# A change to a kernel

A Trainium2 kernel in Tile for eight cores. Each change is traced through the code before it is run; then its result is given, and at the end why.

## The inputs

From the reference program:

~~~python
kernel_name = 'mk_seq_preln_d1_jaxref_r8_e00280'
~~~

The reference program's inputs, by name, type and shape, before any split over the cores:

~~~text
L0_attn_x: bfloat16 [4, 1024, 128]
L0_attn_w_qkv: bfloat16 [128, 384]
L0_attn_b_qkv: bfloat16 [384]
L0_attn_w_out: bfloat16 [128, 128]
L0_attn_b_out: bfloat16 [128]
L0_attn_w1_rpe: bfloat16 [1, 32]
L0_attn_b1_rpe: bfloat16 [32]
L0_attn_w2_rpe: bfloat16 [32, 16]
L0_attn_b2_rpe: bfloat16 [16]
L0_ffn_router_w: bfloat16 [8, 128]
L0_ffn_w_gate: bfloat16 [8, 128, 256]
L0_ffn_w_up: bfloat16 [8, 128, 256]
L0_ffn_w_down: bfloat16 [8, 256, 128]
~~~

## The kernel

This version passes the check below.

~~~python
import contextlib
import numpy as np
import concourse.bass as bass
from concourse import mybir
F32 = mybir.dt.float32
BF16 = mybir.dt.bfloat16
U32 = mybir.dt.uint32
ACT = mybir.ActivationFunctionType
ALU = mybir.AluOpType
ET = mybir.EngineType
H = 16
TR = 896
NW = 640
def input_shard_spec():
    return {"L0_attn_x": (("core_a", "core_b"), None, None)}
def _bf16(a):
    import ml_dtypes
    return np.asarray(a, np.float32).astype(ml_dtypes.bfloat16)
def _consts(nc):
    def grp(off):
        r = np.concatenate([np.arange(NW) + off, np.arange(NW) + 512 + off]).astype(np.float32)
        rel = (np.sign(r) * np.log1p(np.abs(r))).astype(np.float32)
        return np.repeat(rel.reshape(2, 1, NW), 32, axis=1).reshape(64, NW)
    relc = np.concatenate([grp(-511), grp(-1023), grp(1)], axis=0)
    hm = np.zeros((128, 16), np.float32)
    for h in range(H):
        hm[8 * h : 8 * h + 8, h] = 1.0 / np.sqrt(8.0)
    pack = np.concatenate(
        [np.eye(128, dtype=np.float32), hm, np.tile(np.arange(8, dtype=np.float32), (128, 1))], axis=1
    )
    return (
        nc.inline_tensor(np.ascontiguousarray(relc), name="relc"),
        nc.inline_tensor(np.ascontiguousarray(pack), name="cpack"),
        nc.inline_tensor(_bf16(np.concatenate([np.eye(128), np.eye(128)[::-1]], axis=1)), name="identb"),
    )
def _rep(ap, n):
    return bass.AP(ap.tensor, ap.offset, [[0, n]] + [list(d) for d in ap.ap])
def kernel(tc, ins, outs):
    nc = tc.nc
    out = outs[0]
    x = ins["L0_attn_x"]
    relc_d, cpack_d, identb_d = _consts(nc)
    eg_d = [nc.dram_tensor("eg0", [32, NW], BF16), nc.dram_tensor("eg1", [32, NW], BF16)]
    with contextlib.ExitStack() as es:
        cst = es.enter_context(tc.tile_pool(name="cst", bufs=1))
        wk = es.enter_context(tc.tile_pool(name="wk", bufs=3))
        pp = es.enter_context(tc.tile_pool(name="pp", bufs=8))
        pq = es.enter_context(tc.tile_pool(name="pq", bufs=3))
        ps = es.enter_context(tc.tile_pool(name="ps", bufs=2, space=bass.MemoryType.PSUM))
        pm = es.enter_context(tc.tile_pool(name="pm", bufs=2, space=bass.MemoryType.PSUM))
        po = es.enter_context(tc.tile_pool(name="po", bufs=1, space=bass.MemoryType.PSUM))
        es.enter_context(tc.manual_schedule(engines={ET.PE, ET.Activation, ET.DVE, ET.Pool, ET.SP}))
        def psS(dtype=F32):
            return ps.tile([128, 1024 if dtype == F32 else 2048], dtype, tag="S", name="S")
        def psM(dtype=F32):
            return pm.tile([128, 512 if dtype == F32 else 1024], dtype, tag="M", name="M")
        def ct(shape, dtype, name):
            return cst.tile(shape, dtype, name=name)
        relo = ct([64, NW], F32, "relo")
        relt = ct([128, NW], F32, "relt")
        xt = ct([128, 8, 128], BF16, "xt")
        nc.sync.dma_start(out=relo[:], in_=relc_d[0:64, :])
        pid = nc.sync.partition_id()
        half = pid % 2
        t0 = half * 512
        nc.sync.dma_start(out=xt[:, 0, :], in_=x[0, bass.ds(t0, 128), :])
        nc.sync.dma_start(
            out=xt[:, 1:4, :], in_=x[0, bass.ds(t0 + 128, 384), :].rearrange("(n p) c -> p n c", p=128)
        )
        nc.sync.dma_start(
            out=xt[:, 4:8, :], in_=x[0, bass.ds(512 - t0, 512), :].rearrange("(n p) c -> p n c", p=128)
        )
        nc.sync.dma_start(out=relt[64:128, :], in_=relc_d[bass.ds(half * 64 + 64, 64), :])
        w1c = ct([128, 1], BF16, "w1c")
        b1c = ct([128, 1], BF16, "b1c")
        w2c = ct([128, 16], BF16, "w2c")
        b2c = ct([32, 1], BF16, "b2c")
        wqkv = ct([128, 384], BF16, "wqkv")
        identbj = ct([128, 256], BF16, "identb_s")
        bqk = ct([128, 3], BF16, "bqk")
        nc.scalar.dma_start(out=w1c[:], in_=_rep(ins["L0_attn_w1_rpe"].rearrange("o h -> h o"), 4))
        nc.scalar.dma_start(out=b1c[:], in_=_rep(ins["L0_attn_b1_rpe"].rearrange("(h o) -> h o", o=1), 4))
        warm = ct([1, 2], F32, "warm")
        warm2 = ct([1, 2], F32, "warm2")
        nc.vector.memset(warm[:], 0.5)
        nc.scalar.activation(out=warm2[:], in_=warm[:], func=ACT.Exp)
        nc.scalar.dma_start(out=wqkv[:], in_=ins["L0_attn_w_qkv"][:, :])
        nc.scalar.dma_start(out=identbj[:], in_=identb_d[:, :])
        nc.scalar.dma_start(out=bqk[:], in_=ins["L0_attn_b_qkv"].rearrange("(k p) -> p k", p=128))
        identb = identbj[:, 0:128]
        identj = identbj[:, 128:256]
        warmp = ct([1, 2], F32, "warmp")
        nc.gpsimd.tensor_tensor(out=warmp[:], in0=warm[:], in1=warm[:], op=ALU.pow)
        nc.gpsimd.dma_start(out=w2c[:], in_=_rep(ins["L0_attn_w2_rpe"][:, :], 4))
        nc.gpsimd.dma_start(out=b2c[:], in_=_rep(ins["L0_attn_b2_rpe"].rearrange("(h o) -> h o", o=1), 2))
        nhalf = ct([128, 8], F32, "nhalf")
        nc.vector.memset(nhalf[:], -0.5)
        ones1 = ct([1, 128], BF16, "ones1")
        nc.vector.memset(ones1[:], 1.0)
        w2b = ct([128, 2, 16], F32, "w2b")
        nc.vector.memset(w2b[:], 0.0)
        vaug = ct([128, 8, H, 9], BF16, "vaug")
        nc.vector.memset(vaug[:], 1.0)
        w1f = ct([128, 1], F32, "w1f")
        b1f = ct([128, 1], F32, "b1f")
        b2f = ct([32, 1], F32, "b2f")
        nc.vector.tensor_copy(out=w1f[:], in_=w1c[:])
        nc.vector.tensor_copy(out=b1f[:], in_=b1c[:])
        for c in range(4):
            s = slice(32 * c, 32 * c + 32)
            nc.vector.tensor_copy(out=w2b[s, c % 2, :], in_=w2c[s, :])
        nc.vector.tensor_copy(out=b2f[:], in_=b2c[:])
        hid = ct([128, NW], F32, "hid")
        egs = [ct([32, NW], BF16, "egs0"), ct([32, NW], BF16, "egs1")]
        tab = [ct([128, H, TR], BF16, "tab0"), ct([128, H, TR], BF16, "tab1")]
        def bias_hid(reg, rel):
            s = slice(64 * reg, 64 * reg + 64)
            nc.scalar.activation(out=hid[s, :], in_=rel, func=ACT.Relu, scale=w1f[s, :], bias=b1f[s, :])
        def bias_mm(reg):
            s = slice(64 * reg, 64 * reg + 64)
            f = psS()
            for a, b in ((0, 512), (512, NW)):
                nc.tensor.matmul(
                    out=f[0:32, a:b],
                    lhsT=w2b[s].rearrange("p a b -> p (a b)"),
                    rhs=hid[s, a:b],
                    start=True,
                    stop=True,
                )
            return f
        def bias_exp(reg, f):
            nc.scalar.activation(out=egs[reg][:], in_=f[0:32, 0:NW], func=ACT.Exp, bias=b2f[:])
            nc.sync.dma_start(out=eg_d[reg][:, :], in_=egs[reg][:])
        def table(reg, c0, c1):
            g = c0 // 512
            src = eg_d[reg][16 * g : 16 * g + 16, c0 - 512 * g : c1 - 512 * g]
            src = bass.AP(src.tensor, src.offset, [[1, 128]] + [list(d) for d in src.ap])
            nc.sync.dma_start(out=tab[reg][:, :, c0:c1], in_=src)
        st = ct([128, 8, 6], F32, "st")
        mv = ct([128, 8, 2], F32, "mv")
        ve = ct([128, 8], F32, "ve")
        rstd = ct([128, 8], F32, "rstd")
        xn = ct([128, 8, 128], BF16, "xn")
        xnT = ct([128, 1024], BF16, "xnT")
        def ln_stats(a, b):
            for n in range(a, b):
                nc.vector.bn_stats(out=st[:, n, :], in_=xt[:, n, :])
                nc.vector.bn_aggr(out=mv[:, n, :], in_=st[:, n, :])
            nc.vector.tensor_scalar(
                out=ve[:, a:b], in0=mv[:, a:b, 1], scalar1=1e-5, scalar2=None, op0=ALU.add
            )
            nc.gpsimd.tensor_tensor(out=rstd[:, a:b], in0=ve[:, a:b], in1=nhalf[:, a:b], op=ALU.pow)
        def ln_apply(a, b):
            for n in range(a, b):
                nc.vector.tensor_scalar(
                    out=xn[:, n, :],
                    in0=xt[:, n, :],
                    scalar1=mv[:, n, 0:1],
                    scalar2=rstd[:, n : n + 1],
                    op0=ALU.subtract,
                    op1=ALU.mult,
                )
        def ln_transpose(a, b):
            tp = psM(BF16)
            for n in range(a, b):
                nc.tensor.transpose(out=tp[:, 128 * (n - a) : 128 * (n - a) + 128], in_=xn[:, n, :], identity=identj)
            return tp
        KT = ct([128, 1024], BF16, "KT")
        qT = ct([128, 512], BF16, "qT")
        qexp = ct([128, 4, H, 128], BF16, "qexp")
        bf = ct([128, 1], F32, "bf")
        def mm_k(ps_, a, b):
            nc.tensor.matmul(out=ps_, lhsT=wqkv[:, 128:256], rhs=xnT[:, 128 * a : 128 * b], start=True, stop=True)
        def mm_q(ps_, a, b):
            nc.tensor.matmul(out=ps_, lhsT=wqkv[:, 0:128], rhs=xnT[:, 128 * a : 128 * b], start=True, stop=True)
        def mm_v(ps_, a, b):
            for n in range(a, b):
                nc.tensor.matmul(
                    out=ps_[:, 128 * (n - a) : 128 * (n - a) + 128],
                    lhsT=xnT[:, 128 * n : 128 * n + 128],
                    rhs=wqkv[:, 256:384],
                    start=True,
                    stop=True,
                )
        def ev_q(ps_, a, b):
            n = b - a
            nc.scalar.activation(
                out=qT[:, 128 * a : 128 * b].rearrange("p (n c) -> p n c", n=n),
                in_=ps_.rearrange("p (n c) -> p n c", n=n)[:, :, ::-1],
                func=ACT.Identity,
                bias=bf[:],
            )
        def ev_v(ps_, a, b):
            nc.scalar.copy(
                out=vaug[:, a:b, :, 0:8].rearrange("p n h d -> p (n h) d"),
                in_=ps_.rearrange("p (m d) -> p m d", d=8),
            )
        def q_mask(h, a, b):
            nc.vector.tensor_scalar(
                out=qexp[:, a:b, h, :],
                in0=qT[:, 128 * a : 128 * b].rearrange("p (n c) -> p n c", n=b - a),
                scalar1=hmask[:, h : h + 1],
                scalar2=None,
                op0=ALU.mult,
            )
        O_tiles = {}
        P_tiles = {}
        pend_mul, pend_av = [], []
        n_mul = [0]
        def kb_of(kp_, k):
            return (3, 7)[kp_ // 2] - 2 * (kp_ % 2) - k
        def unit_qk(qt, kp_, k, o):
            S = psS()
            kb = kb_of(kp_, k)
            for i in range(2):
                nc.tensor.matmul(
                    out=S[:, 512 * i : 512 * i + 512],
                    lhsT=KT[:, 128 * kb : 128 * kb + 128],
                    rhs=qexp[:, qt, 8 * o + 4 * i : 8 * o + 4 * i + 4, :],
                    start=True,
                    stop=True,
                )
            return S
        def unit_exp(qt, kp_, k, o, S):
            key = (qt, kp_, o)
            if key not in P_tiles:
                P_tiles[key] = [pp.tile([128, 2, 8, 128], BF16, tag="P", name="P"), 0]
            e = P_tiles[key]
            nc.scalar.activation(out=e[0][:, k], in_=S[:], func=ACT.Exp)
            e[1] += 1
            if e[1] == 2:
                pend_mul.append((key, P_tiles.pop(key)[0]))
        def do_mul():
            key, P = pend_mul.pop(0)
            qt, kp_, o = key
            P2 = pq.tile([128, 2, 8, 128], BF16, tag="P2", name="P2")
            c0 = 128 * (qt + 2 * (kp_ % 2))
            nc.vector.tensor_tensor(
                out=P2[:],
                in0=P[:],
                in1=tab[kp_ // 2][:, 8 * o : 8 * o + 8, c0 : c0 + 256].rearrange("p h (k c) -> p k h c", k=2),
                op=ALU.mult,
            )
            pend_av.append((key, P2))
        av_count = {}
        def do_av():
            (qt, kp_, o), P2 = pend_av.pop(0)
            if qt not in O_tiles:
                O_tiles[qt] = po.tile([128, H, 9], F32, tag="O", name="O")
                av_count[qt] = 0
            O = O_tiles[qt]
            for k in range(2):
                for hh in range(8):
                    h = 8 * o + hh
                    nc.tensor.matmul(
                        out=O[:, h, :],
                        lhsT=P2[:, k, hh, :],
                        rhs=vaug[:, kb_of(kp_, k), h, :],
                        start=(av_count[qt] == 0 and k == 0 and hh == 0),
                        stop=(av_count[qt] >= 6 and k == 1),
                        skip_group_check=True,
                    )
            av_count[qt] += 1
            if av_count[qt] == 8:
                gens.append(post(qt, post_norm(qt)))
        def post_norm(qt):
            O = O_tiles.pop(qt)
            rec = wk.tile([128, H], F32, name="rec")
            nc.vector.reciprocal(out=rec[:], in_=O[:, :, 8])
            on = wk.tile([128, H, 8], BF16, name="on")
            nc.vector.tensor_tensor(
                out=on[:],
                in0=O[:, :, 0:8],
                in1=rec[:].rearrange("p (h o) -> p h o", o=1).to_broadcast([128, H, 8]),
                op=ALU.mult,
            )
            return on
        def post(qt, on):
            t1 = psM(BF16)
            nc.tensor.transpose(out=t1[:, 0:128], in_=on[:].rearrange("p h d -> p (h d)"), identity=identb)
            yield
            onT = wk.tile([128, 128], BF16, name="onT")
            nc.vector.tensor_copy(out=onT[:], in_=t1[:, 0:128])
            yield
            yp = psM()
            nc.tensor.matmul(out=yp[:, 0:128], lhsT=onT[:], rhs=wout[:], start=True, stop=False)
            nc.tensor.matmul(out=yp[:, 0:128], lhsT=ones1[:], rhs=brow2[:, 0, :], start=False, stop=False)
            nc.tensor.matmul(out=yp[:, 0:128], lhsT=ones1[:], rhs=brow2[:, 1, :], start=False, stop=True)
            yield
            x2 = wk.tile([128, 128], F32, name="x2")
            nc.vector.tensor_tensor(out=x2[:], in0=yp[:, 0:128], in1=xt[:, qt, :], op=ALU.add)
            st2 = wk.tile([128, 6], F32, name="st2")
            mv2 = wk.tile([128, 2], F32, name="mv2")
            nc.vector.bn_stats(out=st2[:], in_=x2[:])
            nc.vector.bn_aggr(out=mv2[:], in_=st2[:])
            rs2 = wk.tile([128, 1], F32, name="rs2")
            ve2 = wk.tile([128, 1], F32, name="ve2")
            nc.gpsimd.tensor_scalar(out=ve2[:], in0=mv2[:, 1:2], scalar1=1e-5, scalar2=None, op0=ALU.add)
            nc.gpsimd.tensor_tensor(out=rs2[:], in0=ve2[:], in1=nhalf[:, 0:1], op=ALU.pow)
            yield
            yield
            xn2 = wk.tile([128, 128], F32, name="xn2")
            nc.vector.tensor_scalar(
                out=xn2[:], in0=x2[:], scalar1=mv2[:, 0:1], scalar2=rs2[:], op0=ALU.subtract, op1=ALU.mult
            )
            yield
            t2 = psM()
            nc.tensor.transpose(out=t2[:, 0:128], in_=xn2[:], identity=identf)
            yield
            xTf = wk.tile([128, 128], F32, name="xTf")
            xTb = wk.tile([128, 128], BF16, name="xTb")
            nc.vector.tensor_copy(out=xTf[:], in_=t2[:, 0:128])
            nc.gpsimd.tensor_copy(out=xTb[:], in_=xTf[:])
            yield
            lp = psM()
            nc.tensor.matmul(out=lp[:, 0:8], lhsT=xTf[:], rhs=rwf[:], start=True, stop=True)
            yield
            lg = wk.tile([128, 8], F32, name="lg")
            nc.vector.tensor_copy(out=lg[:], in_=lp[:, 0:8])
            mx = wk.tile([128, 8], F32, name="mx")
            ix = wk.tile([128, 8], U32, name="ix")
            nc.vector.max(out=mx[:], in_=lg[:])
            nc.vector.max_index(out=ix[:], in_max=mx[:], in_values=lg[:])
            yield
            th2 = wk.tile([128, 2], F32, name="th2")
            nc.scalar.activation(out=th2[:], in_=mx[:, 0:2], func=ACT.Tanh, scale=0.5)
            ixf = wk.tile([128, 2], F32, name="ixf")
            nc.gpsimd.tensor_copy(out=ixf[:], in_=ix[:, 0:2])
            yield
            yield
            sg = wk.tile([128, 2], F32, name="sg")
            sm = wk.tile([128, 1], F32, name="sm")
            nc.vector.tensor_scalar(
                out=sg[:], in0=th2[:], scalar1=1.0, scalar2=2e-10, op0=ALU.add, op1=ALU.add, accum_out=sm[:]
            )
            nc.vector.reciprocal(out=sm[:], in_=sm[:])
            ve = nc.gpsimd if qt < 3 else nc.vector
            ve.tensor_scalar(out=sg[:], in0=sg[:], scalar1=sm[:], scalar2=0.5, op0=ALU.mult, op1=ALU.mult)
            e0 = wk.tile([128, 8], F32, name="e0")
            e1 = wk.tile([128, 8], F32, name="e1")
            ge = wk.tile([128, 8], BF16, name="ge")
            ve.tensor_scalar(
                out=e0[:], in0=iota8, scalar1=ixf[:, 0:1], scalar2=sg[:, 0:1], op0=ALU.is_equal, op1=ALU.mult
            )
            ve.tensor_scalar(
                out=e1[:], in0=iota8, scalar1=ixf[:, 1:2], scalar2=sg[:, 1:2], op0=ALU.is_equal, op1=ALU.mult
            )
            ve.tensor_tensor(out=ge[:], in0=e0[:], in1=e1[:], op=ALU.add)
            yield
            if qt < 3:
                yield
            yield
            xg = wk.tile([128, 8, 128], BF16, name="xg")
            gbs = []
            for half_ in range(2):
                gb = psM()
                gbs.append(gb)
                for i in range(4):
                    e = 4 * half_ + i
                    nc.tensor.matmul(
                        out=gb[:, 128 * i : 128 * i + 128],
                        lhsT=ge[:, e : e + 1].to_broadcast([128, 128]),
                        rhs=identb,
                        start=True,
                        stop=True,
                    )
            yield
            for half_ in range(2):
                nc.vector.tensor_tensor(
                    out=xg[:, 4 * half_ : 4 * half_ + 4, :],
                    in0=gbs[half_][:].rearrange("p (e t) -> p e t", e=4),
                    in1=xTb[:].rearrange("p (o t) -> p o t", o=1).to_broadcast([128, 4, 128]),
                    op=ALU.mult,
                )
            yield
            Y = po.tile([128, 128], F32, tag="Y", name="Y")
            gus, ths, hts = {}, {}, {}
            for j in range(10):
                if j - 1 in gus:
                    gu, th = gus.pop(j - 1), ths.pop(j - 1)
                    ag = wk.tile([128, 256], BF16, name="ag")
                    nc.vector.scalar_tensor_tensor(
                        out=ag[:], in0=th[:], scalar=1.0, in1=gu[:, 0:256], op0=ALU.add, op1=ALU.mult
                    )
                    hT = wk.tile([128, 2, 128], BF16, name="hT")
                    nc.vector.tensor_tensor(
                        out=hT[:].rearrange("p a t -> p (a t)"), in0=ag[:], in1=gu[:, 256:512], op=ALU.mult
                    )
                    hts[j - 1] = hT
                if j < 8:
                    gu = psM()
                    for k in range(2):
                        nc.tensor.matmul(
                            out=gu[:, 128 * k : 128 * k + 128],
                            lhsT=wg[:, j, 128 * k : 128 * k + 128],
                            rhs=xTb[:],
                            start=True,
                            stop=True,
                        )
                    for k in range(2):
                        nc.tensor.matmul(
                            out=gu[:, 256 + 128 * k : 256 + 128 * k + 128],
                            lhsT=wu[:, j, 128 * k : 128 * k + 128],
                            rhs=xg[:, j, :],
                            start=True,
                            stop=True,
                        )
                    th = wk.tile([128, 256], BF16, name="th")
                    nc.scalar.activation(out=th[:], in_=gu[:, 0:256], func=ACT.Tanh, scale=0.5)
                    gus[j], ths[j] = gu, th
                yield
                for e in list(hts) if j >= 9 else [j - 2]:
                    if e not in hts:
                        continue
                    hT = hts.pop(e)
                    for k in range(2):
                        nc.tensor.matmul(
                            out=Y[:],
                            lhsT=hT[:, k, :],
                            rhs=wd[:, e, k, :],
                            start=(e == 0 and k == 0),
                            stop=(e == 7 and k == 1),
                        )
                yield
            nc.vector.tensor_tensor(out=yall[:, qt, :], in0=Y[:], in1=x2[:], op=ALU.add)
            yield
        bias_hid(0, relo[:])
        ln_stats(0, 1)
        ln_stats(1, 4)
        cpack = ct([128, 152], F32, "cpack_s")
        nc.gpsimd.dma_start(out=cpack[:], in_=cpack_d[:, :])
        identf = cpack[:, 0:128]
        hmask = cpack[:, 128:144]
        iota8 = cpack[:, 144:152]
        f0 = bias_mm(0)
        bias_exp(0, f0)
        table(0, 256, 512)
        table(0, 0, 256)
        ln_apply(0, 1)
        tpa = ln_transpose(0, 1)
        nc.vector.tensor_copy(out=bf[:], in_=bqk[:, 0:1])
        nc.vector.tensor_copy(out=xnT[:, 0:128], in_=tpa[:, 0:128])
        qa = psM()
        mm_q(qa[:, 0:128], 0, 1)
        mm_k(qa[:, 128:256], 0, 1)
        mm_v(qa[:, 256:384], 0, 1)
        ev_q(qa[:, 0:128], 0, 1)
        nc.scalar.copy(out=KT[:, 0:128], in_=qa[:, 128:256])
        ln_apply(1, 4)
        ev_v(qa[:, 256:384], 0, 1)
        tpb = ln_transpose(1, 4)
        for h in range(8):
            q_mask(h, 0, 1)
        nc.vector.tensor_copy(out=xnT[:, 128:512], in_=tpb[:, 0:384])
        u_order = [(0, 1, 1, 0), (0, 1, 1, 1), (0, 1, 0, 0), (0, 1, 0, 1)]
        for qt in range(4):
            for kp_ in (1, 0, 2, 3) if qt == 0 else range(4):
                for o in range(2):
                    for k in range(2):
                        if (qt, kp_, k, o) not in u_order:
                            u_order.append((qt, kp_, k, o))
        wout = ct([128, 128], BF16, "wout")
        bout = ct([1, 128], BF16, "bout")
        rwb = ct([128, 8], BF16, "rwb")
        wg = ct([128, 8, 256], BF16, "wg")
        wu = ct([128, 8, 256], BF16, "wu")
        wd = ct([128, 8, 2, 128], BF16, "wd")
        brow = ct([1, 128], F32, "brow")
        brow2 = ct([1, 2, 128], BF16, "brow2")
        rwf = ct([128, 8], F32, "rwf")
        def prologue_rest():
            kb_ = psM()
            mm_k(kb_[:, 0:384], 1, 4)
            for h in range(8, 16):
                q_mask(h, 0, 1)
            nc.vector.tensor_copy(out=KT[:, 128:512], in_=kb_[:, 0:384])
            yield
            vb = psM()
            mm_v(vb[:, 0:384], 1, 4)
            ln_stats(4, 8)
            ev_v(vb[:, 0:384], 1, 4)
            nc.gpsimd.dma_start(out=wout[:], in_=ins["L0_attn_w_out"][:, :])
            yield
            bias_hid(1, relt[64:128, :])
            qb = psM()
            mm_q(qb[:, 0:384], 1, 4)
            ev_q(qb[:, 0:384], 1, 4)
            ln_apply(4, 8)
            yield
            tpc = ln_transpose(4, 8)
            nc.vector.tensor_copy(out=xnT[:, 512:1024], in_=tpc[:, 0:512])
            yield
            f1 = bias_mm(1)
            bias_exp(1, f1)
            table(1, 256, 512)
            table(1, 0, 256)
            nc.gpsimd.dma_start(out=bout[:], in_=ins["L0_attn_b_out"].rearrange("(o c) -> o c", o=1))
            nc.gpsimd.dma_start(out=rwb[:], in_=ins["L0_ffn_router_w"].rearrange("e d -> d e"))
            yield
            kc = psM()
            mm_k(kc[:], 4, 8)
            nc.vector.tensor_copy(out=KT[:, 512:1024], in_=kc[:])
            vc = psM()
            mm_v(vc[:], 4, 8)
            ev_v(vc[:], 4, 8)
            nc.sync.dma_start(out=wg[:], in_=ins["L0_ffn_w_gate"].rearrange("e d h -> d e h"))
            nc.sync.dma_start(out=wu[:], in_=ins["L0_ffn_w_up"].rearrange("e d h -> d e h"))
            nc.sync.dma_start(out=wd[:], in_=ins["L0_ffn_w_down"].rearrange("e (k p) d -> p e k d", p=128))
            for r in range(2):
                table(r, 512, 640)
            for r in range(2):
                table(r, 640, 768)
            for r in range(2):
                table(r, 768, 896)
            yield
            br = psM()
            nc.tensor.matmul(out=br[0:1, 0:128], lhsT=bqk[:, 2:3], rhs=wout[:], start=True, stop=False)
            nc.tensor.matmul(out=br[0:1, 0:128], lhsT=ones1[:, 0:1], rhs=bout[:], start=False, stop=True)
            nc.vector.tensor_copy(out=brow[:], in_=br[0:1, 0:128])
            nc.vector.tensor_copy(out=brow2[:, 0, :], in_=brow[:])
            nc.vector.tensor_tensor(out=brow2[:, 1, :], in0=brow[:], in1=brow2[:, 0, :], op=ALU.subtract)
            nc.vector.tensor_copy(out=rwf[:], in_=rwb[:])
            yield
            for h in range(16):
                q_mask(h, 1, 4)
                if h % 4 == 3:
                    yield
        yall = ct([128, 4, 128], BF16, "yall")
        gens = []
        def step():
            for g_ in list(gens):
                try:
                    next(g_)
                except StopIteration:
                    gens.remove(g_)
        N = len(u_order)
        pro = prologue_rest()
        S_next = unit_qk(*u_order[0])
        for n in range(N):
            next(pro, None)
            unit_exp(*u_order[n], S_next)
            step()
            if n + 1 < N:
                S_next = unit_qk(*u_order[n + 1])
            if pend_mul and n >= 8 and (len(pend_mul) > 1 or n % 2 == 0):
                do_mul()
            if len(pend_av) > 1:
                do_av()
            step()
        while pend_mul:
            do_mul()
            step()
        while pend_av:
            do_av()
        while gens:
            step()
        every = cst.tile([128, 8, 512], BF16, name="every")
        with tc.collective(replica_groups=[list(range(8))], shared_outs=[every[:]], sems=1) as cc:
            (recv,) = cc.sems
            inc = cc.remote_dma_broadcast_einops(
                every[:], yall[:].rearrange("p n c -> p (n c)"), remote_sem=recv, repeat="R p f -> S p R f"
            )
            cc.wait_inc(recv, inc, acquire=[every[:]])
        of = out.rearrange("b t c -> (b t) c").rearrange("(r q p) c -> p r q c", r=8, p=128)
        nc.sync.dma_start(out=of[:, 0:4], in_=every[:, 0:4, :].rearrange("p r (q c) -> p r q c", q=4))
        nc.scalar.dma_start(out=of[:, 4:8], in_=every[:, 4:8, :].rearrange("p r (q c) -> p r q c", q=4))
~~~

## The check

Each version is built for the chip and then run in the instruction-level simulator with its race detector on. The run must end, and the outputs must be finite and agree with the reference within bounds. A version can fail by a data race, a semaphore race, a deadlock, NaN or inf, wrong values, a read of memory that it has not written, or a refusal by the build. The simulator fills memory that was never written with NaN and refuses most reads of bytes that still belong to an earlier tile. Tile gives a tile its slot at its first write; tiles of one tag take their slots in the order in which the code first writes them, while other ready work may be reordered; a deadlock over slots is found when the kernel is built.

## Change 1, to the kernel above

~~~diff
--- before.py
+++ after.py
@@ -45,7 +45,7 @@
         cst = es.enter_context(tc.tile_pool(name="cst", bufs=1))
         wk = es.enter_context(tc.tile_pool(name="wk", bufs=3))
         pp = es.enter_context(tc.tile_pool(name="pp", bufs=8))
-        pq = es.enter_context(tc.tile_pool(name="pq", bufs=3))
+        pq = es.enter_context(tc.tile_pool(name="pq", bufs=4))
         ps = es.enter_context(tc.tile_pool(name="ps", bufs=2, space=bass.MemoryType.PSUM))
         pm = es.enter_context(tc.tile_pool(name="pm", bufs=2, space=bass.MemoryType.PSUM))
         po = es.enter_context(tc.tile_pool(name="po", bufs=1, space=bass.MemoryType.PSUM))
@@ -104,12 +104,20 @@
         w1f = ct([128, 1], F32, "w1f")
         b1f = ct([128, 1], F32, "b1f")
         b2f = ct([32, 1], F32, "b2f")
+        w2h = ct([128, 2, 16], BF16, "w2h")
+        cpack = ct([128, 152], F32, "cpack_s")
+        nc.gpsimd.dma_start(out=cpack[:], in_=cpack_d[:, :])
+        identf = cpack[:, 0:128]
+        hmask = cpack[:, 128:144]
+        iota8 = cpack[:, 144:152]
         nc.vector.tensor_copy(out=w1f[:], in_=w1c[:])
         nc.vector.tensor_copy(out=b1f[:], in_=b1c[:])
-        for c in range(4):
-            s = slice(32 * c, 32 * c + 32)
-            nc.vector.tensor_copy(out=w2b[s, c % 2, :], in_=w2c[s, :])
-        nc.vector.tensor_copy(out=b2f[:], in_=b2c[:])
+        def rpe_weights():
+            for c in range(4):
+                s = slice(32 * c, 32 * c + 32)
+                nc.vector.tensor_copy(out=w2b[s, c % 2, :], in_=w2c[s, :])
+            nc.vector.tensor_copy(out=b2f[:], in_=b2c[:])
+            nc.gpsimd.tensor_copy(out=w2h[:], in_=w2b[:])
         hid = ct([128, NW], F32, "hid")
         egs = [ct([32, NW], BF16, "egs0"), ct([32, NW], BF16, "egs1")]
         tab = [ct([128, H, TR], BF16, "tab0"), ct([128, H, TR], BF16, "tab1")]
@@ -128,8 +136,27 @@
                     stop=True,
                 )
             return f
-        def bias_exp(reg, f):
-            nc.scalar.activation(out=egs[reg][:], in_=f[0:32, 0:NW], func=ACT.Exp, bias=b2f[:])
+        hhi = ct([128, NW], BF16, "hhi")
+        hlo = ct([128, NW], BF16, "hlo")
+        def bias_split():
+            s = slice(64, 128)
+            nc.gpsimd.tensor_copy(out=hhi[s, :], in_=hid[s, :])
+            nc.gpsimd.tensor_tensor(out=hlo[s, :], in0=hid[s, :], in1=hhi[s, :], op=ALU.subtract)
+        def bias_mm_split(a, b):
+            s = slice(64, 128)
+            f = psM()
+            for i, hh in enumerate((hhi, hlo)):
+                nc.tensor.matmul(
+                    out=f[0:32, 0 : b - a],
+                    lhsT=w2h[s].rearrange("p a b -> p (a b)"),
+                    rhs=hh[s, a:b],
+                    start=(i == 0),
+                    stop=(i == 1),
+                )
+            return f
+        def bias_exp(reg, f, a=0, b=NW):
+            nc.scalar.activation(out=egs[reg][:, a:b], in_=f[0:32, 0 : b - a], func=ACT.Exp, bias=b2f[:])
+        def bias_out(reg):
             nc.sync.dma_start(out=eg_d[reg][:, :], in_=egs[reg][:])
         def table(reg, c0, c1):
             g = c0 // 512
@@ -142,10 +169,10 @@
         rstd = ct([128, 8], F32, "rstd")
         xn = ct([128, 8, 128], BF16, "xn")
         xnT = ct([128, 1024], BF16, "xnT")
-        def ln_stats(a, b):
-            for n in range(a, b):
-                nc.vector.bn_stats(out=st[:, n, :], in_=xt[:, n, :])
-                nc.vector.bn_aggr(out=mv[:, n, :], in_=st[:, n, :])
+        def ln_bn(n):
+            nc.vector.bn_stats(out=st[:, n, :], in_=xt[:, n, :])
+            nc.vector.bn_aggr(out=mv[:, n, :], in_=st[:, n, :])
+        def ln_rstd(a, b):
             nc.vector.tensor_scalar(
                 out=ve[:, a:b], in0=mv[:, a:b, 1], scalar1=1e-5, scalar2=None, op0=ALU.add
             )
@@ -167,7 +194,7 @@
             return tp
         KT = ct([128, 1024], BF16, "KT")
         qT = ct([128, 512], BF16, "qT")
-        qexp = ct([128, 4, H, 128], BF16, "qexp")
+        qexp = ct([128, H, 4, 128], BF16, "qexp")
         bf = ct([128, 1], F32, "bf")
         def mm_k(ps_, a, b):
             nc.tensor.matmul(out=ps_, lhsT=wqkv[:, 128:256], rhs=xnT[:, 128 * a : 128 * b], start=True, stop=True)
@@ -195,14 +222,13 @@
                 out=vaug[:, a:b, :, 0:8].rearrange("p n h d -> p (n h) d"),
                 in_=ps_.rearrange("p (m d) -> p m d", d=8),
             )
-        def q_mask(h, a, b):
-            nc.vector.tensor_scalar(
-                out=qexp[:, a:b, h, :],
-                in0=qT[:, 128 * a : 128 * b].rearrange("p (n c) -> p n c", n=b - a),
-                scalar1=hmask[:, h : h + 1],
-                scalar2=None,
-                op0=ALU.mult,
-            )
+        def q_mask(h, a, b, eng=None):
+            o_ = qexp[:, h, a:b, :].rearrange("p n c -> p (n c)")
+            i_ = qT[:, 128 * a : 128 * b]
+            if eng is nc.scalar:
+                nc.scalar.activation(out=o_, in_=i_, func=ACT.Copy, scale=hmask[:, h : h + 1])
+            else:
+                nc.vector.tensor_scalar(out=o_, in0=i_, scalar1=hmask[:, h : h + 1], scalar2=None, op0=ALU.mult)
         O_tiles = {}
         P_tiles = {}
         pend_mul, pend_av = [], []
@@ -216,7 +242,7 @@
                 nc.tensor.matmul(
                     out=S[:, 512 * i : 512 * i + 512],
                     lhsT=KT[:, 128 * kb : 128 * kb + 128],
-                    rhs=qexp[:, qt, 8 * o + 4 * i : 8 * o + 4 * i + 4, :],
+                    rhs=qexp[:, 8 * o + 4 * i : 8 * o + 4 * i + 4, qt, :],
                     start=True,
                     stop=True,
                 )
@@ -425,31 +451,37 @@
             nc.vector.tensor_tensor(out=yall[:, qt, :], in0=Y[:], in1=x2[:], op=ALU.add)
             yield
         bias_hid(0, relo[:])
-        ln_stats(0, 1)
-        ln_stats(1, 4)
-        cpack = ct([128, 152], F32, "cpack_s")
-        nc.gpsimd.dma_start(out=cpack[:], in_=cpack_d[:, :])
-        identf = cpack[:, 0:128]
-        hmask = cpack[:, 128:144]
-        iota8 = cpack[:, 144:152]
-        f0 = bias_mm(0)
-        bias_exp(0, f0)
-        table(0, 256, 512)
-        table(0, 0, 256)
+        ln_bn(0)
+        ln_rstd(0, 1)
+        rpe_weights()
+        ln_bn(1)
         ln_apply(0, 1)
         tpa = ln_transpose(0, 1)
         nc.vector.tensor_copy(out=bf[:], in_=bqk[:, 0:1])
         nc.vector.tensor_copy(out=xnT[:, 0:128], in_=tpa[:, 0:128])
+        bias_hid(1, relt[64:128, :])
+        ln_bn(2)
+        ln_bn(3)
+        ln_rstd(1, 4)
+        bias_split()
         qa = psM()
         mm_q(qa[:, 0:128], 0, 1)
         mm_k(qa[:, 128:256], 0, 1)
         mm_v(qa[:, 256:384], 0, 1)
+        f0 = bias_mm(0)
         ev_q(qa[:, 0:128], 0, 1)
         nc.scalar.copy(out=KT[:, 0:128], in_=qa[:, 128:256])
+        for h in range(4):
+            q_mask(h, 0, 1)
+            q_mask(4 + h, 0, 1, nc.scalar)
+        ev_v(qa[:, 256:384], 0, 1)
         ln_apply(1, 4)
-        ev_v(qa[:, 256:384], 0, 1)
         tpb = ln_transpose(1, 4)
-        for h in range(8):
+        bias_exp(0, f0)
+        bias_out(0)
+        table(0, 256, 512)
+        table(0, 0, 256)
+        for h in range(8, 12):
             q_mask(h, 0, 1)
         nc.vector.tensor_copy(out=xnT[:, 128:512], in_=tpb[:, 0:384])
         u_order = [(0, 1, 1, 0), (0, 1, 1, 1), (0, 1, 0, 0), (0, 1, 0, 1)]
@@ -469,45 +501,50 @@
         brow2 = ct([1, 2, 128], BF16, "brow2")
         rwf = ct([128, 8], F32, "rwf")
         def prologue_rest():
+            yield
             kb_ = psM()
             mm_k(kb_[:, 0:384], 1, 4)
-            for h in range(8, 16):
+            for h in range(12, 16):
                 q_mask(h, 0, 1)
             nc.vector.tensor_copy(out=KT[:, 128:512], in_=kb_[:, 0:384])
+            for n in range(4, 8):
+                ln_bn(n)
+            ln_rstd(4, 8)
             yield
             vb = psM()
             mm_v(vb[:, 0:384], 1, 4)
-            ln_stats(4, 8)
+            nc.gpsimd.dma_start(out=wout[:], in_=ins["L0_attn_w_out"][:, :])
             ev_v(vb[:, 0:384], 1, 4)
-            nc.gpsimd.dma_start(out=wout[:], in_=ins["L0_attn_w_out"][:, :])
-            yield
-            bias_hid(1, relt[64:128, :])
             qb = psM()
             mm_q(qb[:, 0:384], 1, 4)
+            ln_apply(4, 8)
+            yield
+            tpc = ln_transpose(4, 8)
             ev_q(qb[:, 0:384], 1, 4)
-            ln_apply(4, 8)
-            yield
-            tpc = ln_transpose(4, 8)
             nc.vector.tensor_copy(out=xnT[:, 512:1024], in_=tpc[:, 0:512])
-            yield
-            f1 = bias_mm(1)
-            bias_exp(1, f1)
-            table(1, 256, 512)
-            table(1, 0, 256)
-            nc.gpsimd.dma_start(out=bout[:], in_=ins["L0_attn_b_out"].rearrange("(o c) -> o c", o=1))
-            nc.gpsimd.dma_start(out=rwb[:], in_=ins["L0_ffn_router_w"].rearrange("e d -> d e"))
             yield
             kc = psM()
             mm_k(kc[:], 4, 8)
             nc.vector.tensor_copy(out=KT[:, 512:1024], in_=kc[:])
+            nc.gpsimd.dma_start(out=bout[:], in_=ins["L0_attn_b_out"].rearrange("(o c) -> o c", o=1))
+            nc.gpsimd.dma_start(out=rwb[:], in_=ins["L0_ffn_router_w"].rearrange("e d -> d e"))
             vc = psM()
             mm_v(vc[:], 4, 8)
+            yield
             ev_v(vc[:], 4, 8)
+            f1 = bias_mm_split(0, 512)
+            f2 = bias_mm_split(512, NW)
+            yield
+            bias_exp(1, f1, 0, 512)
+            bias_exp(1, f2, 512, NW)
+            bias_out(1)
+            table(1, 0, 256)
+            table(1, 256, 512)
             nc.sync.dma_start(out=wg[:], in_=ins["L0_ffn_w_gate"].rearrange("e d h -> d e h"))
             nc.sync.dma_start(out=wu[:], in_=ins["L0_ffn_w_up"].rearrange("e d h -> d e h"))
-            nc.sync.dma_start(out=wd[:], in_=ins["L0_ffn_w_down"].rearrange("e (k p) d -> p e k d", p=128))
             for r in range(2):
                 table(r, 512, 640)
+            nc.sync.dma_start(out=wd[:], in_=ins["L0_ffn_w_down"].rearrange("e (k p) d -> p e k d", p=128))
             for r in range(2):
                 table(r, 640, 768)
             for r in range(2):
@@ -517,13 +554,13 @@
             nc.tensor.matmul(out=br[0:1, 0:128], lhsT=bqk[:, 2:3], rhs=wout[:], start=True, stop=False)
             nc.tensor.matmul(out=br[0:1, 0:128], lhsT=ones1[:, 0:1], rhs=bout[:], start=False, stop=True)
             nc.vector.tensor_copy(out=brow[:], in_=br[0:1, 0:128])
-            nc.vector.tensor_copy(out=brow2[:, 0, :], in_=brow[:])
-            nc.vector.tensor_tensor(out=brow2[:, 1, :], in0=brow[:], in1=brow2[:, 0, :], op=ALU.subtract)
-            nc.vector.tensor_copy(out=rwf[:], in_=rwb[:])
+            nc.gpsimd.tensor_copy(out=brow2[:, 0, :], in_=brow[:])
+            nc.gpsimd.tensor_tensor(out=brow2[:, 1, :], in0=brow[:], in1=brow2[:, 0, :], op=ALU.subtract)
+            nc.gpsimd.tensor_copy(out=rwf[:], in_=rwb[:])
             yield
             for h in range(16):
                 q_mask(h, 1, 4)
-                if h % 4 == 3:
+                if h % 2 == 1:
                     yield
         yall = ct([128, 4, 128], BF16, "yall")
         gens = []
@@ -542,9 +579,9 @@
             step()
             if n + 1 < N:
                 S_next = unit_qk(*u_order[n + 1])
-            if pend_mul and n >= 8 and (len(pend_mul) > 1 or n % 2 == 0):
+            if pend_mul and n >= 6 and (n % 3 < 2 if n < 22 else n % 2 == 0):
                 do_mul()
-            if len(pend_av) > 1:
+            if len(pend_av) > (2 if n < 24 else 1):
                 do_av()
             step()
         while pend_mul:
~~~

### Trace

1. Hunks in order.
- `pq` goes from `bufs=3` to `bufs=4` (tag `P2`).
- `w2h` is new. The `cpack` load and its views move up. The `w2b`/`b2f` copies move into `rpe_weights`.
- `hhi`, `hlo`, `bias_split` and `bias_mm_split` (PSUM tag `M`) are new. `bias_exp` takes a column range and `bias_out` is split off.
- `ln_stats` becomes `ln_bn` and `ln_rstd`.
- `qexp` becomes `[128, H, 4, 128]`. `q_mask` gains a ScalarE form, and the `rhs` in `unit_qk` is re-indexed.
- The straight prologue is reordered. Its masks now cover heads 0..7 and then 8..11.
- `prologue_rest` gets a leading `yield`, masks heads 12..15, and moves its later stages and table DMAs.
- `brow2`/`rwf` copies move to GpSimd. Masks for query tiles 1..3 yield every two heads.
- The conditions for `do_mul` and `do_av` change.

2. Space. One more `P2` slot is 2*8*128*2 = 4096 B. `hhi` and `hlo` add 1280 B each, `w2h` 64 B. The largest tiles are `tab` 57344, `P` 32768, `P2` 16384, `qexp` 16384, weights 12288 and `every` 8192, together 143360 B. The remaining constants and the three-deep `wk` tiles come to roughly 50 KB, so the sum is about 193 KB against about 208 KiB. PSUM keeps two 2-bank `S` slots, two `M` slots, `O` and `Y`: eight banks. Space closes.

3. Are `w2b`, `w2h` and `hmask` written before their reads? `rpe_weights()` is called before `f0 = bias_mm(0)`, and it writes `w2b`, `b2f` and `w2h`. The first `w2h` read is `bias_mm_split(0, 512)`, much later. The `cpack` DMA is issued before any `q_mask`. `bias_hid(1, relt[64:128, :])` follows the `relt` load and fills `hid[64:128]`; `bias_split()` comes after it. Every name has its writer first.

4. Is the split matmul legal? Both operands are BF16, on partitions 64..127. The two matmuls accumulate with `start=(i == 0)` and `stop=(i == 1)` into one `M` tile of 512 fp32, so the output stays in one bank. `bias_exp` reads `f[0:32, 0 : b - a]`, 512 and then 128 columns, matching what was written. The `hi + lo` sum keeps most of fp32's mantissa, while `w2h` holds the already BF16 `w2c` values exactly. GpSimd touches only SBUF here. This closes.

5. The new `qexp` layout. `qexp[:, h, a:b, :]` is contiguous per head, (b-a)*128 elements, as is `qT[:, 128*a:128*b]`. The read `qexp[:, 8*o+4*i : 8*o+4*i+4, qt, :]` has four runs of 128, step 512 elements, giving 512 columns ordered by head and query as before. The indexing agrees with the writes. The ScalarE mask multiplies by a per-partition `hmask` value. The Trainium skill allows a per-partition scale operand and mentions special operand handling for Copy, without forbidding the pairing.

6. Which heads exist for query tile 0 when attention starts? Before the loop, `q_mask(h, 0, 1)` and `q_mask(4 + h, 0, 1, nc.scalar)` with h = 0..3 write heads 0..7. Then `for h in range(8, 12)` writes heads 8..11. Heads 12..15 are left to `for h in range(12, 16)` inside `prologue_rest`, now below a bare `yield`.

7. The first trips by hand. `S_next = unit_qk(*u_order[0])` uses (0, 1, 1, 0): o = 0, `kb_of` = 3 - 2 - 1 = 0, heads 0..7 and `KT[:, 0:128]`. All of these are written.
At n = 0, `next(pro, None)` enters the generator and stops at the leading `yield`, emitting nothing. `unit_exp` consumes the first S. `step()` has an empty `gens`. Then `S_next = unit_qk(*u_order[1])` is emitted with (0, 1, 1, 1), so o = 1. Its i = 0 matmul reads heads 8..11. Its i = 1 matmul reads `qexp[:, 12:16, 0, :]`.
At n = 1, `next(pro, None)` finally emits `q_mask` for heads 12..15.

8. Could some other line fill those heads earlier? `qexp` is a `bufs=1` constant with no memset; its only writer is `q_mask`. The other calls are `for h in range(16): q_mask(h, 1, 4)`, later and for query tiles 1..3. Could scheduling move the mask ahead of the matmul? Dependencies follow program order, so the matmul precedes the mask and the mask waits on it as a write after read. `manual_schedule` also names PE and DVE. The read therefore finds `qexp[:, 12:16, 0, :]` unwritten: 4*128 BF16 elements on each of 128 partitions. Before the change, the first `next(pro)` masked heads 8..15 ahead of this matmul, so the added `yield` removed that.

9. The remaining stages. `KT[:, 128:512]` is written at n = 1 before `unit_qk(*u_order[2])` reads block 1. `kc` at n = 4 writes blocks 4..7, first read at n = 7. Region 1's tables are emitted at n = 6; the first `kp_` = 2 product finishes its exponentials at n = 9. Masks for query tiles 1..3 take n = 8..15, two heads each, and unit 16 is emitted at the end of n = 15, after heads 14 and 15. These orders hold.

10. Slots. The `M` sequence is `tpa, qa, tpb, kb_, vb, qb, tpc, kc, vc, f1, f2, br`. Each tile's evacuation is emitted before the tile two places later needs its slot: for example, `ev_v(vc)` precedes `f1`, and `f2` takes `vc`'s slot. `br` follows both `bias_exp(1, ...)` calls. For `P2`, `do_av` runs when more than two are pending, so at most three normally wait in four slots. No cycle appears.

11. Weighing. Step 7 holds on every schedule: the second half of unit 1's scores reads `qexp` heads 12..15 before any write. NaN in S, and then in the exponential, would be the consequence, but the unwritten read comes first and is the cause. The forecast is a failure by a read of never-written memory.

Verdict before the run: it reads memory that it has not written, or goes out of bounds (chance of passing: 3 in 100).

### Result

The version read memory that it had not written, or went out of bounds.

~~~text
concourse.bass_interp.WorkerFailure: Worker process crashed during simulation: 1 (exit code 1), 2 (exit code 1), 3 (exit code 1), 4 (exit code 1), 5 (exit code 1), 6 (exit code 1), 7 (exit code 1), 8 (exit code 1)
Worker 1 raised RuntimeError: Attempt to read data for sbuf tensor qexp_178 (id: 43) accessed memory that's uninitialized
(The other workers' errors are in this exception's `raised`, and on stderr.)
~~~

## Trying a fix

Step 7 found this fault: the message's `qexp_178` is the `qexp` constant, and the unwritten part is `qexp[:, 12:16, 0, :]`, read by the second matmul of `unit_qk(*u_order[1])`. The bare `yield` set it off. A repair must emit masks 12..15 by n = 0 at the latest; moving them above it keeps the later stages' delay.

~~~diff
--- before.py
+++ after.py
@@ -502,9 +502,9 @@
         rwf = ct([128, 8], F32, "rwf")
         def prologue_rest():
+            for h in range(12, 16):
+                q_mask(h, 0, 1)
             yield
             kb_ = psM()
             mm_k(kb_[:, 0:384], 1, 4)
-            for h in range(12, 16):
-                q_mask(h, 0, 1)
             nc.vector.tensor_copy(out=KT[:, 128:512], in_=kb_[:, 0:384])
             for n in range(4, 8):
~~~

The first `next(pro, None)` now emits the masks of heads 12..15 before unit 1's scores, so every `qexp` element that unit reads has an earlier writer. The masks need only `qT[:, 0:128]` and `hmask`, both already written. No tile is added, and the later stages keep their trips: `KT` block 1 at n = 1, heads 14 and 15 of query tiles 1..3 at n = 15. A second fault hidden behind the early stop is the remaining risk, judged small. Chance of passing: 90 in 100.

The patched version passed the check.

The run confirms that masking heads 12 to 15 on the first advance removes the unwritten read and that nothing behind it fails the check; the patched version was not run on a chip. It cures the fault and keeps every part of the change. The four masks move one trip earlier, and the rest of that stage stays at n = 1. Widening `for h in range(8, 12)` to 16 and dropping the later loop would be another place to mend.

## Why change 1 failed

The rule comes from the code and the message: the SBUF bytes that a matmul like those of `unit_qk` reads must be written by an instruction that stands earlier in program order than their reader. The loop emits each `unit_qk` one trip ahead, so the masks for unit 1 have to be emitted by the first advance of the generator at the latest. Before the change that first advance held them.

A chip would be harmed (not run): it would multiply whatever SBUF held there, and the resulting scores for four heads go through the exponential into the output.

The trace in hindsight. Steps 6 to 8 decided it, and they hold. The counts hold on recount: `kb_of(1, 1)` is 0, the listed tiles sum to 143360 B, the masks for query tiles 1 to 3 fill n = 8 to 15, and `f2` takes the slot of `vc`. The failing version was built and reached simulation, so the build had already accepted the space of step 2 and found no slot deadlock of the kind step 10 looks for; that run stopped too early to test steps 3 to 5 and 9 in full. The patched version keeps the new `qexp` layout, the ScalarE masks, the split bias matmul and the `P2` schedule, and it passes, so in the simulator those doubts are settled together, though no run tested one of these hunks alone; on a chip they are not run.

To carry over. When a `yield` is added at the head of a generator that interleaves setup with a software-pipelined loop, recount which writes each `next` emits against the reads issued one trip ahead, and check that every head or block the next unit reads is already written.
